# A change to a kernel

A Trainium2 kernel in Tile for eight cores. Each change is traced through the code before it is run; then its result is given, and at the end why.

## The inputs

From the reference program:

~~~python
kernel_name = 'mk_seq_preln_d2_jaxref_r8_7814f9'
~~~

The reference program's inputs, by name, type and shape, before any split over the cores:

~~~text
L0_attn_x: bfloat16 [8, 512, 128]
L0_attn_w: bfloat16 [384, 128]
L0_attn_w_out: bfloat16 [128, 128]
L0_ffn_router_w: bfloat16 [8, 128]
L0_ffn_w1: bfloat16 [8, 128, 512]
L0_ffn_b1: bfloat16 [8, 512]
L0_ffn_w2: bfloat16 [8, 512, 128]
L0_ffn_b2: bfloat16 [8, 128]
L1_attn_w_attn: bfloat16 [128, 144]
L1_attn_w_proj: bfloat16 [128, 128]
L1_ffn_w_freq_real: bfloat16 [128, 128]
L1_ffn_w_freq_imag: bfloat16 [128, 128]
L1_ffn_bias: bfloat16 [128]
~~~

## The kernel

This version passes the check below.

~~~python
import numpy as np
import ml_dtypes
import concourse.bass as bass
from concourse import mybir
F32 = mybir.dt.float32
BF = mybir.dt.bfloat16
ALU = mybir.AluOpType
ACT = mybir.ActivationFunctionType
AX = mybir.AxisListType
SCALE = float(1.0 / np.sqrt(8.0))
CAP = 129
ROUNDS = 3
def input_shard_spec():
    return {"L0_attn_x": (("core_a", "core_b", "hbm"), None, None)}
def _consts():
    n = 128
    i = np.arange(n)
    ident = np.eye(n)
    tri = (i[:, None] <= i[None, :]).astype(np.float64)
    ones = np.ones((n, n))
    blk = (i[:, None] // 8 == i[None, :] // 8).astype(np.float64)
    blk16 = (i[:, None] // 16 == i[None, :] // 16).astype(np.float64)
    ang = 2 * np.pi * ((i[:, None] * i[None, :]) % n) / n
    c, s = np.cos(ang), np.sin(ang)
    return np.concatenate([ident, tri, ones, blk, blk16, c, s, -s], axis=1).astype(ml_dtypes.bfloat16)
def _fconsts():
    p = np.arange(128)
    hm = ((p[:, None] // 8) % 4 == np.arange(4)[None, :]).astype(np.float32)
    kk = ((p % 16) + 1).astype(np.float32)[:, None]
    iota8 = np.broadcast_to(np.arange(8, dtype=np.float32)[None, :], (128, 8))
    selc = ((p[:, None] // 16 == np.arange(8)[None, :]) & (p[:, None] % 16 == 0)).astype(np.float32)
    mh = np.full((128, 4), -0.5, np.float32)
    return np.concatenate([hm, kk, iota8, selc, mh, np.eye(128, dtype=np.float32), np.ones((128, 128), np.float32)], axis=1).astype(np.float32)
def kernel(tc, ins, outs):
    nc = tc.nc
    out = outs[0]
    V, S, P, G = nc.vector, nc.scalar, nc.tensor, nc.gpsimd
    cdram = nc.inline_tensor(_consts(), name="cbf")
    fdram = nc.inline_tensor(_fconsts(), name="cf32")
    with tc.sbuf_pool(name="c", bufs=1) as cp, tc.sbuf_pool(name="w", bufs=2) as wp, \
            tc.psum_pool(name="ps", bufs=1) as pp:
        xb = cp.tile([128, 4, 128], BF, name="xb")
        xv = ins["L0_attn_x"][:, :, :].rearrange("b (c p) d -> p (b c) d", p=128)
        nc.sync.dma_start(out=xb[:, 0:2, :], in_=xv[:, 0:2, :])
        nc.scalar.dma_start(out=xb[:, 2:4, :], in_=xv[:, 2:4, :])
        cs = cp.tile([128, 8 * 128], BF, name="cs")
        nc.sync.dma_start(out=cs[:], in_=cdram[:, :])
        w0 = cp.tile([128, 3, 128], BF, name="w0")
        nc.scalar.dma_start(out=w0[:], in_=ins["L0_attn_w"][:, :].rearrange("(k p) d -> p k d", p=128))
        cf = cp.tile([128, 281], F32, name="cf")
        nc.sync.dma_start(out=cf[:], in_=fdram[:, :])
        wout = cp.tile([128, 128], BF, name="wout")
        nc.sync.dma_start(out=wout[:], in_=ins["L0_attn_w_out"][:, :])
        rw = cp.tile([8, 128], BF, name="rw")
        nc.sync.dma_start(out=rw[:], in_=ins["L0_ffn_router_w"][:, :])
        W1r = [cp.tile([128, 4, 512], BF, name=f"w1r{g}") for g in range(2)]
        W1b = [cp.tile([128, 4, 512], BF, name=f"w1b{g}") for g in range(2)]
        W1 = [cp.tile([128, 4, 512], BF, name=f"w1_{g}") for g in range(2)]
        W2 = [cp.tile([128, 4, 4, 128], BF, name=f"w2_{g}") for g in range(2)]
        w1d = ins["L0_ffn_w1"]
        for g in range(2):
            es = slice(4 * g, 4 * g + 4)
            nc.sync.dma_start(out=W1r[g][:], in_=w1d[es, :, :].rearrange("e d h -> d e h"))
            nc.sync.dma_start(out=W1b[g][:], in_=w1d[es, 127, :][None, :, :].to_broadcast([128, 4, 512]))
            nc.sync.dma_start(out=W1[g][127:128, :, :], in_=ins["L0_ffn_b1"][es, :][None, :, :])
        for g in range(2):
            es = slice(4 * g, 4 * g + 4)
            nc.sync.dma_start(out=W2[g][:], in_=ins["L0_ffn_w2"][es, :, :].rearrange("e (p k) d -> p e k d", k=4))
        b2 = cp.tile([8, 128], BF, name="b2")
        nc.sync.dma_start(out=b2[:], in_=ins["L0_ffn_b2"][:, :])
        wat = cp.tile([128, 144], BF, name="wat")
        nc.sync.dma_start(out=wat[:], in_=ins["L1_attn_w_attn"][:, :])
        wpr = cp.tile([128, 128], BF, name="wpr")
        nc.sync.dma_start(out=wpr[:], in_=ins["L1_attn_w_proj"][:, :])
        wfr = cp.tile([128, 2, 128], BF, name="wfr")
        nc.sync.dma_start(out=wfr[:, 0, :], in_=ins["L1_ffn_w_freq_real"][:, :])
        nc.sync.dma_start(out=wfr[:, 1, :], in_=ins["L1_ffn_w_freq_imag"][:, :])
        fb = cp.tile([1, 128], BF, name="fb")
        nc.sync.dma_start(out=fb[:], in_=ins["L1_ffn_bias"].rearrange("(o d) -> o d", o=1))
        ident, tri, ones, blk, blk16, Cc, Sc, Sn = (cs[:, 128 * i:128 * i + 128] for i in range(8))
        hm = cf[:, 0:4]
        kk = cf[:, 4:5]
        iota8 = cf[:, 5:13]
        selc = cf[:, 13:21]
        mh = cf[:, 21:25]
        idf = cf[:, 25:153]
        onesf = cf[:, 153:281]
        def mm(shape=(128, 512), dt=F32):
            return pp.tile(list(shape), dt, name="mm", tag="mm", bufs=3)
        def unit(shape=(128, 2, 4, 128)):
            return pp.tile(list(shape), F32, name="u", tag="u", bufs=2)
        def sm(shape, dt=F32, name="t", bufs=4):
            return wp.tile(list(shape), dt, name=name, tag=name, bufs=bufs)
        xn1 = cp.tile([128, 4, 128], BF, name="xn1")
        xn2 = cp.tile([128, 4, 128], BF, name="xn2")
        G.memset(xn2[:, :, 127:128], 1.0)
        xnT = cp.tile([128, 4, 128], BF, name="xnT")
        kTx = cp.tile([128, 4, 128], BF, name="kTx")
        kTm = [cp.tile([128, 4, 128], BF, name=f"kTm{i}") for i in range(4)]
        Kt = cp.tile([128, 4, 128], BF, name="Kt")
        Vt = cp.tile([128, 4, 128], BF, name="Vt")
        qsT = cp.tile([128, 4, 128], BF, name="qsT")
        x1 = cp.tile([128, 4, 128], F32, name="x1")
        x2 = cp.tile([128, 4, 128], F32, name="x2")
        xn2T = cp.tile([128, 4, 128], BF, name="xn2T")
        sc = cp.tile([128, 4, 8], F32, name="sc")
        Va = cp.tile([128, 4, 9], BF, name="Va")
        G.memset(Va[:], 1.0)
        def ln(srcs, dsts, n=128):
            k = len(srcs)
            mv = sm([128, k, 2], name=f"mv{k}")
            for i, s in enumerate(srcs):
                st = sm([128, 6], name="st")
                V.bn_stats(out=st[:], in_=s)
                V.bn_aggr(out=mv[:, i, :], in_=st[:])
            ve = sm([128, k], name=f"ve{k}")
            V.tensor_scalar(out=ve[:, :, None], in0=mv[:, :, 1:2], scalar1=1e-5, scalar2=None, op0=ALU.add)
            rs = sm([128, k], name=f"rs{k}")
            G.tensor_tensor(out=rs[:], in0=ve[:], in1=mh[:, 0:k], op=ALU.pow)
            for i, (s, d) in enumerate(zip(srcs, dsts)):
                V.tensor_scalar(out=d[:, 0:n], in0=s[:, 0:n], scalar1=mv[:, i, 0:1], scalar2=rs[:, i:i + 1], op0=ALU.subtract, op1=ALU.mult)
        def transp(srcs, dst, eng):
            t = mm((128, 4, 128), BF)
            for i, s in enumerate(srcs):
                P.transpose(t[:, i, :], s, ident)
            (S.copy if eng is S else V.tensor_copy)(out=dst, in_=t[:, 0:len(srcs), :])
        wT = cp.tile([128, 3, 128], BF, name="wT")
        transp([w0[:, k, :] for k in range(3)], wT[:], S)
        q_exp = []
        for hf in range(2):
            c2 = slice(2 * hf, 2 * hf + 2)
            cc_ = [2 * hf, 2 * hf + 1]
            ln([xb[:, c, :] for c in cc_], [xn1[:, c, :] for c in cc_])
            transp([xn1[:, c, :] for c in cc_], xnT[:, c2, :], S)
            u = unit((128, 2, 512))
            for i, c in enumerate(cc_):
                P.matmul(u[:, i, 0:384], lhsT=xnT[:, c, :], rhs=wT[:].rearrange("p a b -> p (a b)"), start=True, stop=True)
            q3 = u[:, :, 0:128].rearrange("p c (h l) -> p c h l", l=8)
            qm = sm([128, 2, 16], name="qm", bufs=2)
            V.tensor_reduce(out=qm[:], in_=q3, axis=AX.X, op=ALU.max)
            qe = sm([128, 2, 16, 8], name="qe", bufs=2)
            V.tensor_tensor(out=qe[:], in0=q3, in1=qm[:, :, :, None].to_broadcast([128, 2, 16, 8]), op=ALU.subtract)
            ke = sm([128, 2, 128], name="ke", bufs=2)
            S.activation(out=ke[:], in_=u[:, :, 128:256], func=ACT.Exp, scale=SCALE)
            G.tensor_scalar(out=Kt[:, c2, :], in0=ke[:], scalar1=1e-6, scalar2=None, op0=ALU.add)
            S.copy(out=Vt[:, c2, :], in_=u[:, :, 256:384])
            m = mm()
            P.matmul(m[:, 0:256], lhsT=wT[:, 1, :], rhs=xnT[:, c2, :].rearrange("p a b -> p (a b)"), start=True, stop=True)
            S.activation(out=kTx[:, c2, :].rearrange("p a b -> p (a b)"), in_=m[:, 0:256], func=ACT.Exp, scale=SCALE)
            S.activation(out=qe[:], in_=qe[:], func=ACT.Exp, scale=SCALE)
            for i in range(4):
                G.tensor_scalar(out=kTm[i][:, c2, :], in0=kTx[:, c2, :], scalar1=1e-6, scalar2=hm[:, i:i + 1], op0=ALU.add, op1=ALU.mult)
            qsum = sm([128, 2, 16], name="qsum", bufs=2)
            V.tensor_reduce(out=qsum[:], in_=qe[:], axis=AX.X, op=ALU.add)
            kn = mm()
            for i, c in enumerate(cc_):
                for c3 in range(c + 1):
                    P.matmul(kn[:, i * 128:(i + 1) * 128], lhsT=(tri if c3 == c else ones), rhs=Kt[:, c3, :], start=(c3 == 0), stop=(c3 == c))
            den = sm([128, 2, 16, 8], name="den", bufs=2)
            V.tensor_tensor(out=den[:], in0=kn[:, 0:256].rearrange("p (c h l) -> p c h l", c=2, l=8), in1=qsum[:, :, :, None].to_broadcast([128, 2, 16, 8]), op=ALU.mult)
            V.reciprocal(out=den[:], in_=den[:])
            qs = sm([128, 2, 128], BF, name="qs", bufs=2)
            V.tensor_tensor(out=qs[:].rearrange("p a b -> p (a b)"), in0=qe[:].rearrange("p c h l -> p (c h l)"), in1=den[:].rearrange("p c h l -> p (c h l)"), op=ALU.mult)
            transp([qs[:, i, :] for i in range(2)], qsT[:, c2, :], S)
        rwd = cp.tile([8, 128], F32, name="rwd")
        rwh = cp.tile([8, 2, 128], BF, name="rwh")
        rw127 = cp.tile([8, 1], F32, name="rw127")
        G.tensor_copy(out=rw127[:], in_=rw[:, 127:128])
        G.tensor_scalar(out=rwd[:], in0=rw[:], scalar1=rw127[:, 0:1], scalar2=None, op0=ALU.subtract)
        G.tensor_copy(out=rwh[:, 0, :], in_=rwd[:])
        G.tensor_tensor(out=rwh[:, 1, :], in0=rwd[:], in1=rwh[:, 0, :], op=ALU.subtract)
        t = mm((128, 4, 128), BF)
        rwT = cp.tile([128, 2, 8], BF, name="rwT")
        for i in range(2):
            P.transpose(t[:, i, 0:8], rwh[:, i, :], ident[0:8, 0:8])
        V.tensor_copy(out=rwT[:], in_=t[:, 0:2, 0:8])
        for e in range(8):
            G.tensor_tensor(out=W1[e // 4][0:127, e % 4, :], in0=W1r[e // 4][0:127, e % 4, :], in1=W1b[e // 4][0:127, e % 4, :], op=ALU.subtract)
        def l0_chunk(c):
            A = wp.tile([128, 4, 4, 128], BF, name="A", tag="A", bufs=3)
            for g in range(2):
                u = unit()
                for i in range(4):
                    for jj in range(2):
                        j = 2 * g + jj
                        P.matmul(u[:, jj, i, :], lhsT=kTm[i][32 * j:32 * j + 32, c, :], rhs=qsT[32 * j:32 * j + 32, c, :], start=True, stop=True)
                uf = u[:].rearrange("p j i t -> p (j i) t")
                af = A[:, 2 * g:2 * g + 2, :, :].rearrange("p j i t -> p (j i) t")
                if g == 0:
                    V.tensor_tensor(out=af, in0=uf, in1=tri[:, None, :].to_broadcast([128, 8, 128]), op=ALU.mult)
                else:
                    S.copy(out=af, in_=uf)
                    G.affine_select(out=af, in_=af, pattern=[[0, 8], [1, 128]], compare_op=ALU.is_ge, fill=0.0, base=0, channel_multiplier=-1)
            y = pp.tile([128, 512], F32, name="y", tag="y", bufs=1)
            if c > 0:
                st = mm()
                for c3 in range(c):
                    P.matmul(st[:, 0:128], lhsT=Kt[:, c3, :], rhs=Vt[:, c3, :], start=(c3 == 0), stop=(c3 == c - 1))
                Sb = sm([128, 128], BF, name="Sb", bufs=2)
                V.tensor_tensor(out=Sb[:], in0=st[:, 0:128], in1=blk, op=ALU.mult)
                P.matmul(y[:, 0:128], lhsT=qsT[:, c, :], rhs=Sb[:], start=True, stop=False)
            for h in range(16):
                P.matmul(y[:, 8 * h:8 * h + 8], lhsT=A[:, h // 4, h % 4, :], rhs=Vt[:, c, 8 * h:8 * h + 8], start=(c == 0 and h == 0), stop=(h == 15))
            yb = sm([128, 128], BF, name="yb", bufs=2)
            S.copy(out=yb[:], in_=y[:, 0:128])
            yT = sm([128, 1, 128], BF, name="yT", bufs=2)
            transp([yb[:]], yT[:], S)
            m = mm()
            P.matmul(m[:, 0:128], lhsT=yT[:, 0, :], rhs=wout[:], start=True, stop=True)
            V.tensor_tensor(out=x1[:, c, :], in0=m[:, 0:128], in1=xb[:, c, :], op=ALU.add)
        pr = cp.tile([128, 512], F32, name="pr")
        scr = cp.tile([128, 4, 8, 16], F32, name="scr")
        for hf in range(2):
            c2 = slice(2 * hf, 2 * hf + 2)
            cc_ = [2 * hf, 2 * hf + 1]
            for c in cc_:
                l0_chunk(c)
            ln([x1[:, c, :] for c in cc_], [xn2[:, c, :] for c in cc_], n=127)
            transp([xn2[:, c, :] for c in cc_], xn2T[:, c2, :], S)
            m = mm()
            for i, c in enumerate(cc_):
                for k in range(2):
                    P.matmul(m[:, 8 * i:8 * i + 8], lhsT=xn2T[:, c, :], rhs=rwT[:, k, :], start=(k == 0), stop=(k == 1))
            lg = m[:, 0:16].rearrange("p (c e) -> p c e", e=8)
            rm = sm([128, 2], name="rm")
            V.tensor_reduce(out=rm[:], in_=lg, axis=AX.X, op=ALU.max)
            z = sm([128, 2, 8], name="z")
            V.tensor_tensor(out=z[:], in0=lg, in1=rm[:, :, None].to_broadcast([128, 2, 8]), op=ALU.subtract)
            S.activation(out=z[:], in_=z[:], func=ACT.Tanh, scale=0.5)
            dn = sm([128, 2, 8], name="dn")
            V.tensor_scalar(out=dn[:], in0=z[:], scalar1=-1.0, scalar2=1.0, op0=ALU.mult, op1=ALU.add)
            V.reciprocal(out=dn[:], in_=dn[:])
            V.scalar_tensor_tensor(out=z[:], in0=z[:], scalar=1.0, in1=dn[:], op0=ALU.add, op1=ALU.mult)
            V.tensor_reduce(out=rm[:], in_=z[:], axis=AX.X, op=ALU.add)
            V.reciprocal(out=rm[:], in_=rm[:])
            V.tensor_tensor(out=sc[:, c2, :], in0=z[:], in1=rm[:, :, None].to_broadcast([128, 2, 8]), op=ALU.mult)
            V.tensor_copy(out=scr[:, c2, :, :], in_=sc[:, c2, :, None].to_broadcast([128, 2, 8, 16]))
        m = mm()
        for c in range(4):
            P.transpose(m[:, c * 128:(c + 1) * 128], scr[:, c, :, :].rearrange("p e k -> p (e k)"), idf)
        S.copy(out=pr[:], in_=m[:])
        junk = cp.tile([128, 512], F32, name="junk")
        lo = sm([128, 1], name="lo")
        V.memset(lo[:], 0.0)
        w = 1.0
        for r in range(ROUNDS):
            w = w / 17.0
            th = sm([128, 1], name="th")
            if r == 0:
                V.tensor_scalar(out=th[:], in0=kk, scalar1=w, scalar2=None, op0=ALU.mult)
            else:
                V.tensor_scalar(out=th[:], in0=kk, scalar1=w, scalar2=lo[:, 0:1], op0=ALU.mult, op1=ALU.add)
            cnt = sm([128, 1], name="cnt")
            V.tensor_scalar(out=junk[:], in0=pr[:], scalar1=th[:, 0:1], scalar2=None, op0=ALU.is_ge, op1=ALU.add, accum_out=cnt[:])
            sel = sm([128, 1], BF, name="sel")
            V.tensor_scalar(out=sel[:], in0=cnt[:], scalar1=CAP - 0.5, scalar2=None, op0=ALU.is_ge)
            n = mm()
            P.matmul(n[:, 0:1], lhsT=blk16, rhs=sel[:], start=True, stop=True)
            lo2 = sm([128, 1], name="lo")
            V.scalar_tensor_tensor(out=lo2[:], in0=n[:, 0:1], scalar=w, in1=lo[:], op0=ALU.mult, op1=ALU.add)
            lo = lo2
        hi = sm([128, 1], name="hi")
        V.tensor_scalar(out=hi[:], in0=lo[:], scalar1=w, scalar2=None, op0=ALU.add)
        cnh = sm([128, 1], name="cnt")
        V.tensor_scalar(out=junk[:], in0=pr[:], scalar1=hi[:, 0:1], scalar2=None, op0=ALU.is_ge, op1=ALU.add, accum_out=cnh[:])
        V.scalar_tensor_tensor(out=junk[:], in0=pr[:], scalar=hi[:, 0:1], in1=pr[:], op0=ALU.is_lt, op1=ALU.mult)
        m8 = sm([128, 8], name="m8")
        V.max(out=m8[:], in_=junk[:])
        av = sm([128, 7], name="av")
        V.tensor_tensor(out=av[:], in0=m8[:, 0:7], in1=m8[:, 1:8], op=ALU.add)
        oh = sm([128, 7], name="oh")
        V.tensor_scalar(out=oh[:], in0=iota8[:, 0:7], scalar1=cnh[:, 0:1], scalar2=CAP - 1.0, op0=ALU.add, op1=ALU.is_equal)
        thf = sm([128, 1], name="thf")
        oh2 = sm([128, 7], name="oh2")
        V.scalar_tensor_tensor(out=oh2[:], in0=oh[:], scalar=0.5, in1=av[:], op0=ALU.mult, op1=ALU.mult, accum_out=thf[:])
        thD = sm([128, 8], name="thD")
        V.tensor_scalar(out=thD[:], in0=selc, scalar1=thf[:, 0:1], scalar2=None, op0=ALU.mult)
        m = mm()
        P.matmul(m[:, 0:8], lhsT=onesf, rhs=thD[:], start=True, stop=True)
        gates = cp.tile([128, 4, 8], F32, name="gates")
        msk = cp.tile([128, 4, 8], F32, name="msk")
        V.tensor_tensor(out=msk[:], in0=sc[:], in1=m[:, None, 0:8].to_broadcast([128, 4, 8]), op=ALU.is_ge)
        V.tensor_tensor(out=gates[:], in0=sc[:], in1=msk[:], op=ALU.mult)
        hT = [[cp.tile([128, 4, 256], BF, name=f"hT{e}_{hf}") for hf in range(2)] for e in range(8)]
        for hf in range(2):
            xr = xn2T[:, 2 * hf:2 * hf + 2, :].rearrange("p a b -> p (a b)")
            for e in range(8):
                u = unit((128, 4, 256))
                w1e = W1[e // 4][:, e % 4, :].rearrange("d (p k) -> d k p", k=4)
                for k in range(4):
                    P.matmul(u[:, k, :], lhsT=w1e[:, k, :], rhs=xr, start=True, stop=True)
                S.activation(out=hT[e][hf][:], in_=u[:], func=ACT.Gelu)
        m = mm()
        gTb = cp.tile([8, 512], BF, name="gTb")
        for c in range(4):
            P.transpose(m[0:8, c * 128:(c + 1) * 128], gates[:, c, :], idf)
        V.tensor_copy(out=gTb[:], in_=m[0:8, :])
        def moe_out(c):
            m = mm()
            P.matmul(m[:, 0:128], lhsT=gTb[:, c * 128:(c + 1) * 128], rhs=b2[:], start=True, stop=True)
            V.tensor_tensor(out=x2[:, c, :], in0=m[:, 0:128], in1=x1[:, c, :], op=ALU.add)
            for g in range(2):
                yp = mm((128, 4, 128))
                for i in range(4):
                    e = 4 * g + i
                    for k in range(4):
                        P.matmul(yp[:, i, :], lhsT=hT[e][c // 2][:, k, (c % 2) * 128:(c % 2) * 128 + 128], rhs=W2[g][:, i, k, :], start=(k == 0), stop=(k == 3))
                for i in range(4):
                    V.scalar_tensor_tensor(out=x2[:, c, :], in0=yp[:, i, :], scalar=gates[:, c, 4 * g + i:4 * g + i + 1], in1=x2[:, c, :], op0=ALU.mult, op1=ALU.add)
        wkm = cp.tile([128, 4, 4, 4, 8], BF, name="wkm")
        G.memset(wkm[:], 0.0)
        for i in range(4):
            G.tensor_copy(out=wkm[:, i, :, i, :], in_=wat[:, None, 128:136].to_broadcast([128, 4, 8]))
        AT = cp.tile([128, 128], BF, name="AT")
        BT = cp.tile([128, 128], BF, name="BT")
        Mf = cp.tile([128, 128], BF, name="Mf")
        m = mm()
        P.matmul(m[:, 0:128], lhsT=wfr[:, 0, :], rhs=Cc, start=True, stop=False)
        P.matmul(m[:, 0:128], lhsT=wfr[:, 1, :], rhs=Sc, start=False, stop=True)
        V.tensor_scalar(out=AT[:], in0=m[:, 0:128], scalar1=1.0 / 128, scalar2=None, op0=ALU.mult)
        m = mm()
        P.matmul(m[:, 0:128], lhsT=wfr[:, 1, :], rhs=Cc, start=True, stop=False)
        P.matmul(m[:, 0:128], lhsT=wfr[:, 0, :], rhs=Sn, start=False, stop=True)
        V.tensor_scalar(out=BT[:], in0=m[:, 0:128], scalar1=1.0 / 128, scalar2=None, op0=ALU.mult)
        m = mm()
        P.matmul(m[:, 0:128], lhsT=AT[:], rhs=Cc, start=True, stop=False)
        P.matmul(m[:, 0:128], lhsT=BT[:], rhs=Sn, start=False, stop=True)
        V.tensor_copy(out=Mf[:], in_=m[:, 0:128])
        xn3 = cp.tile([128, 4, 128], BF, name="xn3")
        xn3T = cp.tile([128, 4, 128], BF, name="xn3T")
        q1T = cp.tile([128, 4, 128], BF, name="q1T")
        k1m = cp.tile([128, 4, 4, 128], BF, name="k1m")
        og = [cp.tile([128, 128], BF, name=f"og{c}") for c in range(4)]
        every = [cp.tile([128, 8, 128], BF, name=f"every{c}") for c in range(4)]
        def l1_prep(c):
            ln([x2[:, c, :]], [xn3[:, c, :]])
            transp([xn3[:, c, :]], xn3T[:, c:c + 1, :], V)
            m = mm()
            P.matmul(m[:, 0:128], lhsT=wat[:, 0:128], rhs=xn3T[:, c, :], start=True, stop=True)
            P.matmul(m[:, 128:136], lhsT=xn3T[:, c, :], rhs=wat[:, 136:144], start=True, stop=True)
            V.tensor_copy(out=q1T[:, c, :], in_=m[:, 0:128])
            V.tensor_copy(out=Va[:, c, 0:8], in_=m[:, 128:136])
            m = mm((128, 4, 128))
            for i in range(4):
                P.matmul(m[:, i, :], lhsT=wkm[:, i, :, :, :].rearrange("p a b c -> p (a b c)"), rhs=xn3T[:, c, :], start=True, stop=True)
            V.tensor_copy(out=k1m[:, c, :, :], in_=m[:])
        def l1_attn(c):
            y = pp.tile([128, 512], F32, name="y", tag="y", bufs=1)
            for sb in range(c + 1):
                Pt = wp.tile([128, 4, 4, 128], BF, name="Pt", tag="A", bufs=3)
                for g in range(2):
                    u = unit()
                    for i in range(4):
                        for jj in range(2):
                            j = 2 * g + jj
                            P.matmul(u[:, jj, i, :], lhsT=k1m[32 * j:32 * j + 32, sb, i, :], rhs=q1T[32 * j:32 * j + 32, c, :], start=True, stop=True)
                    pf = Pt[:, 2 * g:2 * g + 2, :, :].rearrange("p j i t -> p (j i) t")
                    S.activation(out=pf, in_=u[:].rearrange("p j i t -> p (j i) t"), func=ACT.Exp, scale=SCALE)
                    if sb == c:
                        if g == 0:
                            G.affine_select(out=pf, in_=pf, pattern=[[0, 8], [1, 128]], compare_op=ALU.is_ge, fill=0.0, base=0, channel_multiplier=-1)
                        else:
                            V.tensor_tensor(out=pf, in0=pf, in1=tri[:, None, :].to_broadcast([128, 8, 128]), op=ALU.mult)
                for h in range(16):
                    P.matmul(y[:, 9 * h:9 * h + 9], lhsT=Pt[:, h // 4, h % 4, :], rhs=Va[:, sb, :], start=(sb == 0 and h == 0), stop=(sb == c and h == 15), skip_group_check=True)
            return y
        def l1_tail(c, y):
            y9 = y[:, 0:144].rearrange("p (h n) -> p h n", n=9)
            rd = sm([128, 16], name="rd")
            V.reciprocal(out=rd[:, :, None], in_=y9[:, :, 8:9])
            yb = sm([128, 128], BF, name="yb", bufs=2)
            V.tensor_tensor(out=yb[:].rearrange("p (h l) -> p h l", l=8), in0=y9[:, :, 0:8], in1=rd[:, :, None].to_broadcast([128, 16, 8]), op=ALU.mult)
            yT = sm([128, 1, 128], BF, name="yT", bufs=2)
            transp([yb[:]], yT[:], V)
            m = mm()
            P.matmul(m[:, 0:128], lhsT=yT[:, 0, :], rhs=wpr[:], start=True, stop=True)
            x3 = sm([128, 128], name="x3", bufs=2)
            V.tensor_tensor(out=x3[:], in0=m[:, 0:128], in1=x2[:, c, :], op=ALU.add)
            xn = sm([128, 128], BF, name="xn4", bufs=2)
            ln([x3[:]], [xn[:]])
            xnT4 = sm([128, 1, 128], BF, name="xnT4", bufs=2)
            transp([xn[:]], xnT4[:], V)
            m = mm()
            P.matmul(m[:, 0:128], lhsT=xnT4[:, 0, :], rhs=Mf[:], start=True, stop=False)
            P.matmul(m[:, 0:128], lhsT=ones[0:1, :], rhs=fb[:], start=False, stop=True)
            V.tensor_tensor(out=og[c][:], in0=m[:, 0:128], in1=x3[:], op=ALU.add)
        ov = out[:, :, :].rearrange("b (c p) d -> c p b d", p=128)
        with tc.collective(replica_groups=[list(range(8))], shared_outs=[t[:] for t in every], sems=4) as cc:
            for c in range(4):
                moe_out(c)
                l1_prep(c)
            for c in range(4):
                y = l1_attn(c)
                l1_tail(c, y)
                cc.remote_dma_broadcast_einops(every[c][:], og[c][:], remote_sem=cc.sems[c], repeat="R p f -> S p R f")
                cc.wait_inc(cc.sems[c], 16, acquire=[every[c][:]])
                nc.sync.dma_start(out=ov[c, :, 0:4, :], in_=every[c][:, 0:4, :])
                nc.sync.dma_start(out=ov[c, :, 4:8, :], in_=every[c][:, 4:8, :])
~~~

## The check

Each version is built for the chip and then run in the instruction-level simulator with its race detector on. The run must end, and the outputs must be finite and agree with the reference within bounds. A version can fail by a data race, a semaphore race, a deadlock, NaN or inf, wrong values, a read of memory that it has not written, or a refusal by the build. The simulator fills memory that was never written with NaN and refuses most reads of bytes that still belong to an earlier tile. Tile gives a tile its slot at its first write; tiles of one tag take their slots in the order in which the code first writes them, while other ready work may be reordered; a deadlock over slots is found when the kernel is built.

## Change 1, to the kernel above

~~~diff
--- before.py
+++ after.py
@@ -22,15 +22,18 @@
     blk16 = (i[:, None] // 16 == i[None, :] // 16).astype(np.float64)
     ang = 2 * np.pi * ((i[:, None] * i[None, :]) % n) / n
     c, s = np.cos(ang), np.sin(ang)
-    return np.concatenate([ident, tri, ones, blk, blk16, c, s, -s], axis=1).astype(ml_dtypes.bfloat16)
+    tri64 = np.zeros((n, n))
+    tri64[:, :64] = (i[:, None] % 64 <= np.arange(64)[None, :])
+    cen = np.eye(n) - 1.0 / n
+    return np.concatenate([ident, tri, ones, blk, blk16, c, s, -s, tri64, cen], axis=1).astype(ml_dtypes.bfloat16)
 def _fconsts():
     p = np.arange(128)
     hm = ((p[:, None] // 8) % 4 == np.arange(4)[None, :]).astype(np.float32)
     kk = ((p % 16) + 1).astype(np.float32)[:, None]
-    iota8 = np.broadcast_to(np.arange(8, dtype=np.float32)[None, :], (128, 8))
+    iota9 = np.broadcast_to(np.arange(-1, 8, dtype=np.float32)[None, :], (128, 9))
     selc = ((p[:, None] // 16 == np.arange(8)[None, :]) & (p[:, None] % 16 == 0)).astype(np.float32)
     mh = np.full((128, 4), -0.5, np.float32)
-    return np.concatenate([hm, kk, iota8, selc, mh, np.eye(128, dtype=np.float32), np.ones((128, 128), np.float32)], axis=1).astype(np.float32)
+    return np.concatenate([hm, kk, selc, mh, np.eye(128, dtype=np.float32), np.ones((128, 128), np.float32), iota9], axis=1).astype(np.float32)
 def kernel(tc, ins, outs):
     nc = tc.nc
     out = outs[0]
@@ -43,11 +46,11 @@
         xv = ins["L0_attn_x"][:, :, :].rearrange("b (c p) d -> p (b c) d", p=128)
         nc.sync.dma_start(out=xb[:, 0:2, :], in_=xv[:, 0:2, :])
         nc.scalar.dma_start(out=xb[:, 2:4, :], in_=xv[:, 2:4, :])
-        cs = cp.tile([128, 8 * 128], BF, name="cs")
+        cs = cp.tile([128, 10 * 128], BF, name="cs")
         nc.sync.dma_start(out=cs[:], in_=cdram[:, :])
         w0 = cp.tile([128, 3, 128], BF, name="w0")
         nc.scalar.dma_start(out=w0[:], in_=ins["L0_attn_w"][:, :].rearrange("(k p) d -> p k d", p=128))
-        cf = cp.tile([128, 281], F32, name="cf")
+        cf = cp.tile([128, 282], F32, name="cf")
         nc.sync.dma_start(out=cf[:], in_=fdram[:, :])
         wout = cp.tile([128, 128], BF, name="wout")
         nc.sync.dma_start(out=wout[:], in_=ins["L0_attn_w_out"][:, :])
@@ -75,16 +78,17 @@
         wfr = cp.tile([128, 2, 128], BF, name="wfr")
         nc.sync.dma_start(out=wfr[:, 0, :], in_=ins["L1_ffn_w_freq_real"][:, :])
         nc.sync.dma_start(out=wfr[:, 1, :], in_=ins["L1_ffn_w_freq_imag"][:, :])
-        fb = cp.tile([1, 128], BF, name="fb")
-        nc.sync.dma_start(out=fb[:], in_=ins["L1_ffn_bias"].rearrange("(o d) -> o d", o=1))
-        ident, tri, ones, blk, blk16, Cc, Sc, Sn = (cs[:, 128 * i:128 * i + 128] for i in range(8))
+        fb = cp.tile([128, 128], BF, name="fb")
+        nc.sync.dma_start(out=fb[:], in_=ins["L1_ffn_bias"].rearrange("(o d) -> o d", o=1).to_broadcast([128, 128]))
+        ident, tri, ones, blk, blk16, Cc, Sc, Sn, tri64, cen = (cs[:, 128 * i:128 * i + 128] for i in range(10))
+        tri64 = tri64[:, 0:64]
         hm = cf[:, 0:4]
         kk = cf[:, 4:5]
-        iota8 = cf[:, 5:13]
-        selc = cf[:, 13:21]
-        mh = cf[:, 21:25]
-        idf = cf[:, 25:153]
-        onesf = cf[:, 153:281]
+        selc = cf[:, 5:13]
+        mh = cf[:, 13:17]
+        idf = cf[:, 17:145]
+        onesf = cf[:, 145:273]
+        iota9 = cf[:, 273:282]
         def mm(shape=(128, 512), dt=F32):
             return pp.tile(list(shape), dt, name="mm", tag="mm", bufs=3)
         def unit(shape=(128, 2, 4, 128)):
@@ -117,8 +121,9 @@
             V.tensor_scalar(out=ve[:, :, None], in0=mv[:, :, 1:2], scalar1=1e-5, scalar2=None, op0=ALU.add)
             rs = sm([128, k], name=f"rs{k}")
             G.tensor_tensor(out=rs[:], in0=ve[:], in1=mh[:, 0:k], op=ALU.pow)
-            for i, (s, d) in enumerate(zip(srcs, dsts)):
+            for i, (s, d) in enumerate(zip(srcs, dsts or [])):
                 V.tensor_scalar(out=d[:, 0:n], in0=s[:, 0:n], scalar1=mv[:, i, 0:1], scalar2=rs[:, i:i + 1], op0=ALU.subtract, op1=ALU.mult)
+            return mv, ve, rs
         def transp(srcs, dst, eng):
             t = mm((128, 4, 128), BF)
             for i, s in enumerate(srcs):
@@ -126,7 +131,7 @@
             (S.copy if eng is S else V.tensor_copy)(out=dst, in_=t[:, 0:len(srcs), :])
         wT = cp.tile([128, 3, 128], BF, name="wT")
         transp([w0[:, k, :] for k in range(3)], wT[:], S)
-        q_exp = []
+        rq = cp.tile([128, 4, 16], F32, name="rq")
         for hf in range(2):
             c2 = slice(2 * hf, 2 * hf + 2)
             cc_ = [2 * hf, 2 * hf + 1]
@@ -140,28 +145,29 @@
             V.tensor_reduce(out=qm[:], in_=q3, axis=AX.X, op=ALU.max)
             qe = sm([128, 2, 16, 8], name="qe", bufs=2)
             V.tensor_tensor(out=qe[:], in0=q3, in1=qm[:, :, :, None].to_broadcast([128, 2, 16, 8]), op=ALU.subtract)
-            ke = sm([128, 2, 128], name="ke", bufs=2)
-            S.activation(out=ke[:], in_=u[:, :, 128:256], func=ACT.Exp, scale=SCALE)
-            G.tensor_scalar(out=Kt[:, c2, :], in0=ke[:], scalar1=1e-6, scalar2=None, op0=ALU.add)
-            S.copy(out=Vt[:, c2, :], in_=u[:, :, 256:384])
             m = mm()
             P.matmul(m[:, 0:256], lhsT=wT[:, 1, :], rhs=xnT[:, c2, :].rearrange("p a b -> p (a b)"), start=True, stop=True)
             S.activation(out=kTx[:, c2, :].rearrange("p a b -> p (a b)"), in_=m[:, 0:256], func=ACT.Exp, scale=SCALE)
+            ke = sm([128, 2, 128], BF, name="ke", bufs=2)
+            S.activation(out=ke[:], in_=u[:, :, 128:256], func=ACT.Exp, scale=SCALE)
+            V.tensor_scalar(out=Kt[:, c2, :], in0=ke[:], scalar1=1e-6, scalar2=None, op0=ALU.add)
             S.activation(out=qe[:], in_=qe[:], func=ACT.Exp, scale=SCALE)
-            for i in range(4):
-                G.tensor_scalar(out=kTm[i][:, c2, :], in0=kTx[:, c2, :], scalar1=1e-6, scalar2=hm[:, i:i + 1], op0=ALU.add, op1=ALU.mult)
-            qsum = sm([128, 2, 16], name="qsum", bufs=2)
-            V.tensor_reduce(out=qsum[:], in_=qe[:], axis=AX.X, op=ALU.add)
+            S.copy(out=Vt[:, c2, :], in_=u[:, :, 256:384])
             kn = mm()
             for i, c in enumerate(cc_):
                 for c3 in range(c + 1):
                     P.matmul(kn[:, i * 128:(i + 1) * 128], lhsT=(tri if c3 == c else ones), rhs=Kt[:, c3, :], start=(c3 == 0), stop=(c3 == c))
-            den = sm([128, 2, 16, 8], name="den", bufs=2)
-            V.tensor_tensor(out=den[:], in0=kn[:, 0:256].rearrange("p (c h l) -> p c h l", c=2, l=8), in1=qsum[:, :, :, None].to_broadcast([128, 2, 16, 8]), op=ALU.mult)
-            V.reciprocal(out=den[:], in_=den[:])
+            lk = sm([128, 256], name="lk", bufs=2)
+            S.activation(out=lk[:], in_=kn[:, 0:256], func=ACT.Ln)
+            S.activation(out=lk[:], in_=lk[:], func=ACT.Exp, scale=-1.0)
+            for i in range(4):
+                V.tensor_scalar(out=kTm[i][:, c2, :], in0=kTx[:, c2, :], scalar1=1e-6, scalar2=hm[:, i:i + 1], op0=ALU.add, op1=ALU.mult)
             qs = sm([128, 2, 128], BF, name="qs", bufs=2)
-            V.tensor_tensor(out=qs[:].rearrange("p a b -> p (a b)"), in0=qe[:].rearrange("p c h l -> p (c h l)"), in1=den[:].rearrange("p c h l -> p (c h l)"), op=ALU.mult)
+            V.tensor_tensor(out=qs[:].rearrange("p a b -> p (a b)"), in0=qe[:].rearrange("p c h l -> p (c h l)"), in1=lk[:], op=ALU.mult)
             transp([qs[:, i, :] for i in range(2)], qsT[:, c2, :], S)
+            qsum = sm([128, 2, 16], name="qsum", bufs=2)
+            V.tensor_reduce(out=qsum[:], in_=qe[:], axis=AX.X, op=ALU.add)
+            V.reciprocal(out=rq[:, c2, :], in_=qsum[:])
         rwd = cp.tile([8, 128], F32, name="rwd")
         rwh = cp.tile([8, 2, 128], BF, name="rwh")
         rw127 = cp.tile([8, 1], F32, name="rw127")
@@ -176,33 +182,38 @@
         V.tensor_copy(out=rwT[:], in_=t[:, 0:2, 0:8])
         for e in range(8):
             G.tensor_tensor(out=W1[e // 4][0:127, e % 4, :], in0=W1r[e // 4][0:127, e % 4, :], in1=W1b[e // 4][0:127, e % 4, :], op=ALU.subtract)
-        def l0_chunk(c):
-            A = wp.tile([128, 4, 4, 128], BF, name="A", tag="A", bufs=3)
+        def l0_scores(hf):
+            As = []
             for g in range(2):
-                u = unit()
-                for i in range(4):
-                    for jj in range(2):
-                        j = 2 * g + jj
-                        P.matmul(u[:, jj, i, :], lhsT=kTm[i][32 * j:32 * j + 32, c, :], rhs=qsT[32 * j:32 * j + 32, c, :], start=True, stop=True)
-                uf = u[:].rearrange("p j i t -> p (j i) t")
-                af = A[:, 2 * g:2 * g + 2, :, :].rearrange("p j i t -> p (j i) t")
-                if g == 0:
-                    V.tensor_tensor(out=af, in0=uf, in1=tri[:, None, :].to_broadcast([128, 8, 128]), op=ALU.mult)
-                else:
-                    S.copy(out=af, in_=uf)
-                    G.affine_select(out=af, in_=af, pattern=[[0, 8], [1, 128]], compare_op=ALU.is_ge, fill=0.0, base=0, channel_multiplier=-1)
+                A = wp.tile([128, 2, 2, 4, 64], BF, name="A", tag="A", bufs=4)
+                u = unit((128, 2, 2, 4, 64))
+                for ci in range(2):
+                    c = 2 * hf + ci
+                    for i in range(4):
+                        for a in range(2):
+                            for jj in range(2):
+                                j = 2 * g + jj
+                                P.matmul(u[64 * a:64 * a + 64, jj, ci, i, :], lhsT=kTm[i][32 * j:32 * j + 32, c, 64 * a:64 * a + 64], rhs=qsT[32 * j:32 * j + 32, c, 64 * a:64 * a + 64], start=True, stop=True)
+                V.tensor_tensor(out=A[:].rearrange("p j c i t -> p (j c i) t"), in0=u[:].rearrange("p j c i t -> p (j c i) t"), in1=tri64[:, None, :].to_broadcast([128, 16, 64]), op=ALU.mult)
+                As.append(A)
+            return As
+        def l0_chunk(c, As):
             y = pp.tile([128, 512], F32, name="y", tag="y", bufs=1)
-            if c > 0:
-                st = mm()
-                for c3 in range(c):
-                    P.matmul(st[:, 0:128], lhsT=Kt[:, c3, :], rhs=Vt[:, c3, :], start=(c3 == 0), stop=(c3 == c - 1))
-                Sb = sm([128, 128], BF, name="Sb", bufs=2)
-                V.tensor_tensor(out=Sb[:], in0=st[:, 0:128], in1=blk, op=ALU.mult)
-                P.matmul(y[:, 0:128], lhsT=qsT[:, c, :], rhs=Sb[:], start=True, stop=False)
-            for h in range(16):
-                P.matmul(y[:, 8 * h:8 * h + 8], lhsT=A[:, h // 4, h % 4, :], rhs=Vt[:, c, 8 * h:8 * h + 8], start=(c == 0 and h == 0), stop=(h == 15))
+            st = mm()
+            for a in range(2):
+                parts = [(c3, 128) for c3 in range(c)] + ([(c, 64)] if a else [])
+                for n, (c3, kr) in enumerate(parts):
+                    P.matmul(st[:, a * 128:a * 128 + 128], lhsT=Kt[0:kr, c3, :], rhs=Vt[0:kr, c3, :], start=(n == 0), stop=(n == len(parts) - 1))
+            Sb = sm([128, 2, 128], BF, name="Sb", bufs=2)
+            a0 = 1 if c == 0 else 0
+            V.tensor_tensor(out=Sb[:, a0:, :], in0=st[:, a0 * 128:256].rearrange("p (a m) -> p a m", m=128), in1=blk[:, None, :].to_broadcast([128, 2 - a0, 128]), op=ALU.mult)
+            for a in range(2):
+                if a >= a0:
+                    P.matmul(y[64 * a:64 * a + 64, 0:128], lhsT=qsT[:, c, 64 * a:64 * a + 64], rhs=Sb[:, a, :], start=True, stop=False)
+                for h in range(16):
+                    P.matmul(y[64 * a:64 * a + 64, 8 * h:8 * h + 8], lhsT=As[h // 8][64 * a:64 * a + 64, (h // 4) % 2, c % 2, h % 4, :], rhs=Vt[64 * a:64 * a + 64, c, 8 * h:8 * h + 8], start=(a < a0 and h == 0), stop=(h == 15))
             yb = sm([128, 128], BF, name="yb", bufs=2)
-            S.copy(out=yb[:], in_=y[:, 0:128])
+            V.tensor_tensor(out=yb[:].rearrange("p (h l) -> p h l", l=8), in0=y[:, 0:128].rearrange("p (h l) -> p h l", l=8), in1=rq[:, c, :, None].to_broadcast([128, 16, 8]), op=ALU.mult)
             yT = sm([128, 1, 128], BF, name="yT", bufs=2)
             transp([yb[:]], yT[:], S)
             m = mm()
@@ -213,8 +224,9 @@
         for hf in range(2):
             c2 = slice(2 * hf, 2 * hf + 2)
             cc_ = [2 * hf, 2 * hf + 1]
+            As = l0_scores(hf)
             for c in cc_:
-                l0_chunk(c)
+                l0_chunk(c, As)
             ln([x1[:, c, :] for c in cc_], [xn2[:, c, :] for c in cc_], n=127)
             transp([xn2[:, c, :] for c in cc_], xn2T[:, c2, :], S)
             m = mm()
@@ -235,52 +247,64 @@
             V.reciprocal(out=rm[:], in_=rm[:])
             V.tensor_tensor(out=sc[:, c2, :], in0=z[:], in1=rm[:, :, None].to_broadcast([128, 2, 8]), op=ALU.mult)
             V.tensor_copy(out=scr[:, c2, :, :], in_=sc[:, c2, :, None].to_broadcast([128, 2, 8, 16]))
-        m = mm()
+        pT = mm()
         for c in range(4):
-            P.transpose(m[:, c * 128:(c + 1) * 128], scr[:, c, :, :].rearrange("p e k -> p (e k)"), idf)
-        S.copy(out=pr[:], in_=m[:])
+            P.transpose(pT[:, c * 128:(c + 1) * 128], scr[:, c, :, :].rearrange("p e k -> p (e k)"), idf)
+        S.copy(out=pr[:], in_=pT[:])
         junk = cp.tile([128, 512], F32, name="junk")
-        lo = sm([128, 1], name="lo")
-        V.memset(lo[:], 0.0)
-        w = 1.0
+        junk2 = cp.tile([128, 512], F32, name="junk2")
+        w = 1.0 / 17.0
+        lo = None
+        th = sm([128, 1], name="th")
+        V.tensor_scalar(out=th[:], in0=kk, scalar1=w, scalar2=None, op0=ALU.mult)
         for r in range(ROUNDS):
-            w = w / 17.0
-            th = sm([128, 1], name="th")
-            if r == 0:
-                V.tensor_scalar(out=th[:], in0=kk, scalar1=w, scalar2=None, op0=ALU.mult)
-            else:
-                V.tensor_scalar(out=th[:], in0=kk, scalar1=w, scalar2=lo[:, 0:1], op0=ALU.mult, op1=ALU.add)
+            w2 = w / 17.0
             cnt = sm([128, 1], name="cnt")
-            V.tensor_scalar(out=junk[:], in0=pr[:], scalar1=th[:, 0:1], scalar2=None, op0=ALU.is_ge, op1=ALU.add, accum_out=cnt[:])
+            V.tensor_scalar(out=junk[:], in0=pT[:], scalar1=th[:, 0:1], scalar2=None, op0=ALU.is_ge, op1=ALU.add, accum_out=cnt[:])
             sel = sm([128, 1], BF, name="sel")
             V.tensor_scalar(out=sel[:], in0=cnt[:], scalar1=CAP - 0.5, scalar2=None, op0=ALU.is_ge)
             n = mm()
             P.matmul(n[:, 0:1], lhsT=blk16, rhs=sel[:], start=True, stop=True)
+            base = sm([128, 1], name="base")
+            last = r == ROUNDS - 1
+            if lo is None:
+                V.tensor_scalar(out=base[:], in0=kk, scalar1=w2, scalar2=None, op0=ALU.mult)
+            elif last:
+                V.tensor_scalar(out=base[:], in0=lo[:], scalar1=w, scalar2=None, op0=ALU.add)
+            else:
+                V.tensor_scalar(out=base[:], in0=kk, scalar1=w2, scalar2=lo[:, 0:1], op0=ALU.mult, op1=ALU.add)
+            th = sm([128, 1], name="th")
+            V.scalar_tensor_tensor(out=th[:], in0=n[:, 0:1], scalar=w, in1=base[:], op0=ALU.mult, op1=ALU.add)
             lo2 = sm([128, 1], name="lo")
-            V.scalar_tensor_tensor(out=lo2[:], in0=n[:, 0:1], scalar=w, in1=lo[:], op0=ALU.mult, op1=ALU.add)
+            if lo is None:
+                V.tensor_scalar(out=lo2[:], in0=n[:, 0:1], scalar1=w, scalar2=None, op0=ALU.mult)
+            elif not last:
+                V.scalar_tensor_tensor(out=lo2[:], in0=n[:, 0:1], scalar=w, in1=lo[:], op0=ALU.mult, op1=ALU.add)
             lo = lo2
-        hi = sm([128, 1], name="hi")
-        V.tensor_scalar(out=hi[:], in0=lo[:], scalar1=w, scalar2=None, op0=ALU.add)
+            w = w2
+        hi = th
         cnh = sm([128, 1], name="cnt")
-        V.tensor_scalar(out=junk[:], in0=pr[:], scalar1=hi[:, 0:1], scalar2=None, op0=ALU.is_ge, op1=ALU.add, accum_out=cnh[:])
-        V.scalar_tensor_tensor(out=junk[:], in0=pr[:], scalar=hi[:, 0:1], in1=pr[:], op0=ALU.is_lt, op1=ALU.mult)
+        V.scalar_tensor_tensor(out=junk[:], in0=pT[:], scalar=hi[:, 0:1], in1=pr[:], op0=ALU.is_lt, op1=ALU.mult)
+        V.tensor_scalar(out=junk2[:], in0=pT[:], scalar1=hi[:, 0:1], scalar2=None, op0=ALU.is_ge, op1=ALU.add, accum_out=cnh[:])
         m8 = sm([128, 8], name="m8")
         V.max(out=m8[:], in_=junk[:])
-        av = sm([128, 7], name="av")
-        V.tensor_tensor(out=av[:], in0=m8[:, 0:7], in1=m8[:, 1:8], op=ALU.add)
-        oh = sm([128, 7], name="oh")
-        V.tensor_scalar(out=oh[:], in0=iota8[:, 0:7], scalar1=cnh[:, 0:1], scalar2=CAP - 1.0, op0=ALU.add, op1=ALU.is_equal)
+        oh9 = sm([128, 9], name="oh9")
+        G.tensor_scalar(out=oh9[:], in0=iota9, scalar1=cnh[:, 0:1], scalar2=CAP - 1.0, op0=ALU.add, op1=ALU.is_equal)
+        oh = sm([128, 8], name="oh")
+        G.tensor_tensor(out=oh[:], in0=oh9[:, 0:8], in1=oh9[:, 1:9], op=ALU.add)
         thf = sm([128, 1], name="thf")
-        oh2 = sm([128, 7], name="oh2")
-        V.scalar_tensor_tensor(out=oh2[:], in0=oh[:], scalar=0.5, in1=av[:], op0=ALU.mult, op1=ALU.mult, accum_out=thf[:])
+        oh2 = sm([128, 8], name="oh2")
+        V.scalar_tensor_tensor(out=oh2[:], in0=oh[:], scalar=0.5, in1=m8[:], op0=ALU.mult, op1=ALU.mult, accum_out=thf[:])
         thD = sm([128, 8], name="thD")
         V.tensor_scalar(out=thD[:], in0=selc, scalar1=thf[:, 0:1], scalar2=None, op0=ALU.mult)
         m = mm()
         P.matmul(m[:, 0:8], lhsT=onesf, rhs=thD[:], start=True, stop=True)
         gates = cp.tile([128, 4, 8], F32, name="gates")
+        gatb = cp.tile([128, 4, 8], BF, name="gatb")
         msk = cp.tile([128, 4, 8], F32, name="msk")
         V.tensor_tensor(out=msk[:], in0=sc[:], in1=m[:, None, 0:8].to_broadcast([128, 4, 8]), op=ALU.is_ge)
         V.tensor_tensor(out=gates[:], in0=sc[:], in1=msk[:], op=ALU.mult)
+        G.tensor_copy(out=gatb[:], in_=gates[:])
         hT = [[cp.tile([128, 4, 256], BF, name=f"hT{e}_{hf}") for hf in range(2)] for e in range(8)]
         for hf in range(2):
             xr = xn2T[:, 2 * hf:2 * hf + 2, :].rearrange("p a b -> p (a b)")
@@ -290,23 +314,26 @@
                 for k in range(4):
                     P.matmul(u[:, k, :], lhsT=w1e[:, k, :], rhs=xr, start=True, stop=True)
                 S.activation(out=hT[e][hf][:], in_=u[:], func=ACT.Gelu)
-        m = mm()
-        gTb = cp.tile([8, 512], BF, name="gTb")
-        for c in range(4):
-            P.transpose(m[0:8, c * 128:(c + 1) * 128], gates[:, c, :], idf)
-        V.tensor_copy(out=gTb[:], in_=m[0:8, :])
-        def moe_out(c):
-            m = mm()
-            P.matmul(m[:, 0:128], lhsT=gTb[:, c * 128:(c + 1) * 128], rhs=b2[:], start=True, stop=True)
+        gTb = cp.tile([8, 4, 128], BF, name="gTb")
+        def moe_mm(c):
+            u = unit((128, 8, 128))
+            for e in range(8):
+                for k in range(4):
+                    P.matmul(u[:, e, :], lhsT=hT[e][c // 2][:, k, (c % 2) * 128:(c % 2) * 128 + 128], rhs=W2[e // 4][:, e % 4, k, :], start=(k == 0), stop=(k == 3))
+            return u
+        def moe_out(c, u):
+            tb = sm([128, 8, 128], BF, name="tb", bufs=2)
+            V.tensor_tensor(out=tb[:, 0:5, :], in0=u[:, 0:5, :], in1=gates[:, c, 0:5, None].to_broadcast([128, 5, 128]), op=ALU.mult)
+            for e in range(5, 8):
+                S.activation(out=tb[:, e, :], in_=u[:, e, :], func=ACT.Copy, scale=gates[:, c, e:e + 1])
+            m = mm((128, 128), BF)
+            P.transpose(m[0:8, :], gatb[:, c, :], ident)
+            V.tensor_copy(out=gTb[:, c, :], in_=m[0:8, :])
+            m = mm()
+            for e in range(8):
+                P.matmul(m[:, 0:128], lhsT=ident, rhs=tb[:, e, :], start=(e == 0), stop=False)
+            P.matmul(m[:, 0:128], lhsT=gTb[:, c, :], rhs=b2[:], start=False, stop=True)
             V.tensor_tensor(out=x2[:, c, :], in0=m[:, 0:128], in1=x1[:, c, :], op=ALU.add)
-            for g in range(2):
-                yp = mm((128, 4, 128))
-                for i in range(4):
-                    e = 4 * g + i
-                    for k in range(4):
-                        P.matmul(yp[:, i, :], lhsT=hT[e][c // 2][:, k, (c % 2) * 128:(c % 2) * 128 + 128], rhs=W2[g][:, i, k, :], start=(k == 0), stop=(k == 3))
-                for i in range(4):
-                    V.scalar_tensor_tensor(out=x2[:, c, :], in0=yp[:, i, :], scalar=gates[:, c, 4 * g + i:4 * g + i + 1], in1=x2[:, c, :], op0=ALU.mult, op1=ALU.add)
         wkm = cp.tile([128, 4, 4, 4, 8], BF, name="wkm")
         G.memset(wkm[:], 0.0)
         for i in range(4):
@@ -326,24 +353,43 @@
         P.matmul(m[:, 0:128], lhsT=AT[:], rhs=Cc, start=True, stop=False)
         P.matmul(m[:, 0:128], lhsT=BT[:], rhs=Sn, start=False, stop=True)
         V.tensor_copy(out=Mf[:], in_=m[:, 0:128])
+        Mc = cp.tile([128, 128], BF, name="Mc")
+        m = mm()
+        P.matmul(m[:, 0:128], lhsT=cen, rhs=Mf[:], start=True, stop=True)
+        V.tensor_copy(out=Mc[:], in_=m[:, 0:128])
+        wpT = cp.tile([128, 1, 128], BF, name="wpT")
+        transp([wpr[:]], wpT[:], V)
+        WP = cp.tile([128, 2, 128], BF, name="WP")
+        G.tensor_copy(out=WP[:, 0, :], in_=wpr[:])
+        m = mm()
+        P.matmul(m[:, 0:128], lhsT=wpT[:, 0, :], rhs=Mc[:], start=True, stop=True)
+        V.tensor_copy(out=WP[:, 1, :], in_=m[:, 0:128])
         xn3 = cp.tile([128, 4, 128], BF, name="xn3")
         xn3T = cp.tile([128, 4, 128], BF, name="xn3T")
         q1T = cp.tile([128, 4, 128], BF, name="q1T")
         k1m = cp.tile([128, 4, 4, 128], BF, name="k1m")
         og = [cp.tile([128, 128], BF, name=f"og{c}") for c in range(4)]
         every = [cp.tile([128, 8, 128], BF, name=f"every{c}") for c in range(4)]
+        x2b = cp.tile([128, 4, 128], F32, name="x2b")
+        xM = cp.tile([128, 4, 128], F32, name="xM")
         def l1_prep(c):
-            ln([x2[:, c, :]], [xn3[:, c, :]])
+            mv, ve, rs = ln([x2[:, c, :]], [xn3[:, c, :]])
             transp([xn3[:, c, :]], xn3T[:, c:c + 1, :], V)
             m = mm()
             P.matmul(m[:, 0:128], lhsT=wat[:, 0:128], rhs=xn3T[:, c, :], start=True, stop=True)
             P.matmul(m[:, 128:136], lhsT=xn3T[:, c, :], rhs=wat[:, 136:144], start=True, stop=True)
             V.tensor_copy(out=q1T[:, c, :], in_=m[:, 0:128])
+            m2 = mm((128, 4, 128))
+            for i in range(4):
+                P.matmul(m2[:, i, :], lhsT=wkm[:, i, :, :, :].rearrange("p a b c -> p (a b c)"), rhs=xn3T[:, c, :], start=True, stop=True)
+            V.tensor_copy(out=k1m[:, c, :, :], in_=m2[:])
             V.tensor_copy(out=Va[:, c, 0:8], in_=m[:, 128:136])
-            m = mm((128, 4, 128))
-            for i in range(4):
-                P.matmul(m[:, i, :], lhsT=wkm[:, i, :, :, :].rearrange("p a b c -> p (a b c)"), rhs=xn3T[:, c, :], start=True, stop=True)
-            V.tensor_copy(out=k1m[:, c, :, :], in_=m[:])
+            sd = sm([128, 1], name="sd")
+            V.tensor_tensor(out=sd[:], in0=ve[:], in1=rs[:], op=ALU.mult)
+            m = mm()
+            P.matmul(m[:, 0:128], lhsT=xn3T[:, c, :], rhs=Mc[:], start=True, stop=True)
+            V.tensor_scalar(out=xM[:, c, :], in0=m[:, 0:128], scalar1=sd[:, 0:1], scalar2=None, op0=ALU.mult)
+            G.tensor_tensor(out=x2b[:, c, :], in0=x2[:, c, :], in1=fb[:], op=ALU.add)
         def l1_attn(c):
             y = pp.tile([128, 512], F32, name="y", tag="y", bufs=1)
             for sb in range(c + 1):
@@ -373,21 +419,19 @@
             yT = sm([128, 1, 128], BF, name="yT", bufs=2)
             transp([yb[:]], yT[:], V)
             m = mm()
-            P.matmul(m[:, 0:128], lhsT=yT[:, 0, :], rhs=wpr[:], start=True, stop=True)
+            P.matmul(m[:, 0:256], lhsT=yT[:, 0, :], rhs=WP[:].rearrange("p a b -> p (a b)"), start=True, stop=True)
             x3 = sm([128, 128], name="x3", bufs=2)
             V.tensor_tensor(out=x3[:], in0=m[:, 0:128], in1=x2[:, c, :], op=ALU.add)
-            xn = sm([128, 128], BF, name="xn4", bufs=2)
-            ln([x3[:]], [xn[:]])
-            xnT4 = sm([128, 1, 128], BF, name="xnT4", bufs=2)
-            transp([xn[:]], xnT4[:], V)
-            m = mm()
-            P.matmul(m[:, 0:128], lhsT=xnT4[:, 0, :], rhs=Mf[:], start=True, stop=False)
-            P.matmul(m[:, 0:128], lhsT=ones[0:1, :], rhs=fb[:], start=False, stop=True)
-            V.tensor_tensor(out=og[c][:], in0=m[:, 0:128], in1=x3[:], op=ALU.add)
+            mv, ve, rs = ln([x3[:]], None)
+            z = sm([128, 128], name="z4", bufs=2)
+            V.tensor_tensor(out=z[:], in0=m[:, 128:256], in1=xM[:, c, :], op=ALU.add)
+            x3b = sm([128, 128], name="x3b", bufs=2)
+            V.tensor_tensor(out=x3b[:], in0=m[:, 0:128], in1=x2b[:, c, :], op=ALU.add)
+            V.scalar_tensor_tensor(out=og[c][:], in0=z[:], scalar=rs[:, 0:1], in1=x3b[:], op0=ALU.mult, op1=ALU.add)
         ov = out[:, :, :].rearrange("b (c p) d -> c p b d", p=128)
         with tc.collective(replica_groups=[list(range(8))], shared_outs=[t[:] for t in every], sems=4) as cc:
             for c in range(4):
-                moe_out(c)
+                moe_out(c, moe_mm(c))
                 l1_prep(c)
             for c in range(4):
                 y = l1_attn(c)
@@ -395,4 +439,4 @@
                 cc.remote_dma_broadcast_einops(every[c][:], og[c][:], remote_sem=cc.sems[c], repeat="R p f -> S p R f")
                 cc.wait_inc(cc.sems[c], 16, acquire=[every[c][:]])
                 nc.sync.dma_start(out=ov[c, :, 0:4, :], in_=every[c][:, 0:4, :])
-                nc.sync.dma_start(out=ov[c, :, 4:8, :], in_=every[c][:, 4:8, :])
+                (nc.scalar if c == 3 else nc.sync).dma_start(out=ov[c, :, 4:8, :], in_=every[c][:, 4:8, :])
~~~

### Trace

Step 1, the diff in order.
- Constants: `cs` grows from 8 to 10 blocks (tri64, cen). `cf` grows from 281 to 282 columns, reordered, with iota9 replacing iota8.
- `fb` becomes [128,128]. `ln` accepts `dsts=None` and returns `mv, ve, rs`.
- First L0 loop: `ke` becomes BF, `den` goes, `lk` (Ln, then Exp of its negative) comes, `rq` is stored, and Kt and kTm move from GpSimd to Vector.
- `l0_scores(hf)`: tag "A" with bufs=4, 64-token blocks, and `u` of shape (2,2,4,64). `l0_chunk` uses two 64-row halves of `y`.
- Routing: `pT` stays in PSUM, with new `base`, `junk2`, `oh9`.
- MoE: `moe_mm` in tag "u", `tb`, `gatb`, and `gTb` per chunk.
- L1: `Mc`, `wpT`, `WP`, `x2b`, `xM`; the tail has no second transpose. The last output DMA moves to the scalar queue.

Step 2, constants. The widths 4+1+8+4+128+128+9 sum to 282. The slices 0:4, 4:5, 5:13, 13:17, 17:145, 145:273, 273:282 follow the concatenation order. `cs` is 10*128 wide and unpacked by `range(10)`. In bf16, 127/128 and -1/128 are exact, so `cen` is exact.

Step 3, PSUM space. Tag "u" holds 1024 fp32, 4 KiB or two banks, for (2,2,4,64) as for (8,128). Two slots give 4 banks, "mm" 3 and "y" 1: 8 banks, as before.

Step 4, `l0_scores`. In `u[64*a:64*a+64, jj, ci, i, :]` the jj stride is 2*4*64*4 = 2048 bytes, so jj picks the bank. Do two row tiles write one bank? For g=0, bank 0 sees only j=0 and bank 1 only j=1; for g=1, j=2 and j=3. Each bank has one row tile per unit, and a reused slot waits for Vector's read. Each matmul is a complete group with start=True, so cleared bits lose nothing. Every partition and column is written before `A` is read: a covers 0-127; ci, i and t cover the bank.

Step 5, indexing. Head h lies in 32-row group j=h//4 with mask i=h%4. `As[h // 8][..., (h // 4) % 2, c % 2, h % 4, :]` gives g=j//2, jj=j%2, ci=c%2. The mask tri64[p,t] = (p%64 <= t) is causal inside each half.

Step 6, the state, `st`.
- c=0, a=0: parts is empty, nothing is written; a0=1, so `Sb[:, 1:, :]` reads only columns 128:256. For a=1, parts is [(0,64)], start and stop both true.
- c=1: a=0 has [(0,128)], a=1 has [(0,128),(1,64)].
- c=3: a=1 has three full chunks and 64 rows.

The second group's start clears the bank's bits after the first group ended, and data remain. `Sb[:, 0, :]` is unwritten at c=0, and `if a >= a0` skips its read.

Step 7, `y` bits. At c=0, a=0, only h=0 has start. The Trainium skill's PSUM page says such a start clears the bank over the quadrants written, here 0-63, and that later flagless writes overwrite where the bit is clear: heads 1..15 overwrite. For a=1 the K=128 matmul starts over partitions 64-127 and all 128 columns, and the heads add. Its clear cannot reach quadrants 0 and 1. Row tiles 0-63 and 64-127 write one bank, but into different quadrants, and the a=1 state matmul using all rows stands between them. The same page reports the PE-PE collision per bank and quadrant, so the pair does not meet its condition.

Step 8, normalisation. `qs` = qe/kn; `y` is scaled by `rq[:, c, :, None]`, with token = partition and per-head 1/qsum. This equals the old division by kn*qsum. kn is a sum of positive exponentials, so Ln is finite. `rq` is written in both halves before any `l0_chunk`.

Step 9, threshold search. r=0: w=1/17, th=n*w+kk*w2, lo2=n*w. r=1: w=1/289, base=kk*w2+lo. r=2: base=lo+w, th=n*w+lo+w, which is the old hi. The last `lo2` is never written; is it read? `hi = th` and no later line names `lo`. `pT` holds one "mm" slot through the rounds; n rotates through the other two. Vector operands: pT is the only PSUM input beside SBUF `pr`.

Step 10, the one-hot. oh9[j]=1 where j-1+cnt=128. With K=128-cnt, j=K+1, so oh is 1 at K and K+1, giving 0.5*(m8[K]+m8[K+1]). K=0 gives oh[0], oh[1], as before. GpSimd operands are all SBUF.

Step 11, MoE. Eight groups of 4 matmuls fill two banks in sequence. Vector takes e=0..4, Scalar 5..7; bank 1 is shared by both, but Tile serialises engines within a bank. Copy with a [128,1] scale is an ordinary ACTIVATE operand. The bf16 transpose writes a bf16 tile of even length. The identity sum starts at e=0 and stops with the bias matmul, fp32 in PSUM. Rounding `tb` to bf16 costs about 2^-9 relative per expert.

Step 12, L1 algebra. cen is symmetric, so Mc = cen@Mf. WP[1] = wpr@Mc. xM = (xn3@Mc)*sd with sd=ve*rs=sqrt(var+eps), giving x2@Mc up to rounding. Then z*rs is LN(x3)@Mf, and x3b carries x3 plus `fb`, now broadcast to all partitions. `rs` and `ve` are read before their four-slot tags come round.

Step 13, slots. In `l1_prep`, m and m2 are both live, then a third m: 3 slots, and all readers sit on Vector in code order. `Pt` keeps `tag="A", bufs=3` while `A` says 4. Would either count block? With 3, hf=1's second A waits for an hf=0 tile whose readers are the earlier l0_chunk calls; with 4 it does not wait. How the builder treats differing counts is not printed.

Step 14, space and the tail. SBUF grows by roughly 15 KiB (junk2, x2b, xM, tb, one A slot). The four expert-weight pairs take 32 KiB and hT 32 KiB, leaving ample room under 208 KiB. The scalar-queue DMA reads `every[3]` after the acquiring wait_inc, which Tile tracks as a write.

Step 15, weighing. No traced line yields a fault. The riskiest new access is the half-partition accumulation in `y`, closed by the a=1 start covering all 128 columns of its own quadrants. The residual doubts are the differing bufs on tag "A" and added bf16 rounding. The forecast is a pass.

Verdict before the run: it passes the check (chance of passing: 80 in 100).

### Result

The version was refused by the build.

~~~text
AssertionError: In a pool, same tags must have the same bufs, align_bytes and offset, but bufs 3 != 4 or align_bytes 32 != 32 or offset None != None for A
~~~

## Trying a fix

Step 13 names the pair. In pool `wp`, tag A carries the message's 4 from `A` in `l0_scores`, where change 1 raised it, and its 3 from the unchanged `Pt` in `l1_attn`; align_bytes and offset match. The counts must agree, and 4 at `Pt` keeps the change's extra score slot.

~~~diff
--- before.py
+++ after.py
@@ -394,5 +394,5 @@
             y = pp.tile([128, 512], F32, name="y", tag="y", bufs=1)
             for sb in range(c + 1):
-                Pt = wp.tile([128, 4, 4, 128], BF, name="Pt", tag="A", bufs=3)
+                Pt = wp.tile([128, 4, 4, 128], BF, name="Pt", tag="A", bufs=4)
                 for g in range(2):
                     u = unit()
~~~

Both users of tag A then ask for 4 slots. A slot takes the size of `Pt`, 4 KiB per partition, so the tag holds 16 KiB, well within SBUF. The build stopped before scheduling, so later faults may be hidden: `pT` holding one "mm" slot through the rounds, the last `lo2` that is never written, the half-partition sums in `y`, or bf16 rounding. None looks wrong on reading, so a pass is likelier. Chance of passing: 80 in 100.

The patched version passed the check.

The run confirms that the differing counts alone caused the refusal, and that none of the hidden faults feared in the forecast fails the check; the patched version was not run on a chip. The patch cures the fault and gives up no overlap or part of the change, only the SBUF of one more 4 KiB slot than three would take. Lowering `A` in `l0_scores` would also make the counts agree, but would drop the extra score slot.

## Why change 1 failed

Tiles of one tag in a pool share one set of slots, so every call that carries the tag has to state the same count; the assertion's own text gives this rule. Before the change, `A` in `l0_chunk` and `Pt` in `l1_attn` both asked for `bufs=3`, and so they agreed. The different shapes of the two tiles are not the complaint, since a tag's slots are sized to the largest tile that carries it.

On a chip. The build refuses this version, so no program exists and nothing reaches a chip.

The trace in hindsight. The trace went wrong at step 13. It saw that "`Pt` keeps `tag="A", bufs=3` while `A` says 4", asked only whether either count would block on slots, and closed with "How the builder treats differing counts is not printed". Step 15 then left the mismatch as a residual doubt.

Asking only about waits takes for granted that the build accepts the two counts. One set of slots cannot number both 3 and 4, so the two printed `wp.tile` calls already contradict each other.

Step 15's "No traced line yields a fault" was false: the two calls that step 13 compared are the fault. Step 13's slot count itself, a wait with 3 slots and none with 4, is right but does not bear on this refusal.

To carry over. When a change adds a tagged tile, or alters its `bufs`, `align_bytes` or `offset`, search the pool for every other tile call with that tag and compare these values, including calls in later phases that the diff does not touch.
